# A change to a kernel

A Trainium2 kernel in Tile. Each change is traced through the code before it is run; then its result is given, and at the end why.

## The inputs

From the reference program:

~~~python
kernel_name = 'mk_adj_preln_d4_adj_64_70db6f'
~~~

The reference program's inputs, by name, type and shape:

~~~text
x: float32 [4096, 64]
adj: float32 [4096, 4096]
L0_gnn_intent_embeds: float32 [4096, 32]
L0_gnn_W_sp: float32 [6, 64, 32]
L0_gnn_a_sp: float32 [6, 64]
L0_gnn_W_int: float32 [2, 64, 32]
L0_gnn_a_int: float32 [2, 64]
L0_gnn_W_out: float32 [256, 64]
L0_gnn_a_out: float32 [128]
L1_gnn_r: float32 [1]
L1_gnn_w_att: float32 [128, 1]
L1_gnn_b_att: float32 [1]
L2_gnn_W: float32 [128, 64]
L2_gnn_b: float32 [64]
L3_gnn_weight: float32 [64, 64]
L3_gnn_bias: float32 [64]
~~~

## The kernel

This version passes the check below. Parts that the changes do not touch are left out, as marked.

~~~python
# ... lines 1 to 4 stand in the diff
from concourse import bass_isa, mybir
from concourse.masks import make_identity
from concourse._compat import with_exitstack
F32 = mybir.dt.float32
BF16 = mybir.dt.bfloat16
F16 = mybir.dt.float16
F8 = mybir.dt.float8e4
I32 = mybir.dt.int32
I8 = mybir.dt.int8
I16 = mybir.dt.int16
U8 = mybir.dt.uint8
# ... lines 16 to 18 left out
PSUM = bass.MemoryType.PSUM
DRAM = bass.MemoryType.DRAM
RMAX = bass_isa.ReduceOp.max
P = 128
N = 4096
NB = N // P
D = 64
G = 512
NG = N // G
GB = G // P
JT = 4
NQ = NB // JT
# ... lines 31 to 51 left out
HW = N // 2
NS = HW // G
HB = NB // 2
# ... lines 55 to 58 left out
LO = float(1 << 11)
DVE_STEP = 6
SPREAD = 18.0
# ... lines 62 to 83 left out
):
    nc = tc.nc
    NH, F, O = W_sp.shape[0] + W_int.shape[0], W_sp.shape[1], W_sp.shape[2]
# ... lines 87 to 91 left out
    HO = NH * O
    D1 = D + 1
    cpool = ctx.enter_context(tc.tile_pool(name="const", bufs=1))
    npool = ctx.enter_context(tc.tile_pool(name="nodes", bufs=1))
    spool = ctx.enter_context(tc.tile_pool(name="small", bufs=2))
# ... lines 97 to 99 left out
    ones = cpool.tile([P, P], F32, name="ones")
# ... lines 101 to 120 left out
    def over(col, width):
        return col.unsqueeze(2).to_broadcast([P, col.shape[1], width])
    def small(name, width=NB):
        return spool.tile([P, width], F32, name=name, tag=name)
    def layernorm_relu():
        with tc.tile_pool(name="ln", bufs=1) as wide:
# ... lines 127 to 140 left out
    def transpose_to(dst, src, cols, pool, engine_copy):
        ps = pool.tile([P, G], F32, name="tr", tag="misc")
        for b, s in enumerate(src):
            nc.tensor.transpose(ps[:cols, b * P : (b + 1) * P], s, ident)
        engine_copy(dst, ps[:cols, : len(src) * P])
    def row_of(cols, pool):
        ps = pool.tile([P, G], F32, name="row", tag="misc")
# ... lines 148 to 157 left out
        ps = ps_pool.tile([P, GB, width], F32, name="sumsT", tag="misc")
# ... lines 159 to 213 left out
        lp = l0.enter_context(tc.tile_pool(name="l0", bufs=1))
# ... lines 215 to 237 left out
            ps_acc = ha.enter_context(tc.tile_pool(name="ps_acc", bufs=6, space=PSUM))
# ... lines 239 to 331 left out
                    ps_acc.tile([P, G], F32, name=f"acc{k}", tag="acc") for k in range(NH // 2)
# ... lines 333 to 422 left out
        lp = l1.enter_context(tc.tile_pool(name="l1", bufs=1))
        wide = l1.enter_context(tc.tile_pool(name="l1wide", bufs=2))
        work = l1.enter_context(tc.tile_pool(name="l1work", bufs=3))
        ps_acc = l1.enter_context(tc.tile_pool(name="ps_vacc", bufs=2, space=PSUM))
        ps_dist = l1.enter_context(tc.tile_pool(name="ps_dist", bufs=2, space=PSUM))
        ps = l1.enter_context(tc.tile_pool(name="ps_l1", bufs=2, space=PSUM))
# ... lines 429 to 531 left out
                            pn = ps_dist.tile([P, G], F32, name="pn", tag="pn")
                            nc.tensor.matmul(pn, lhsT=LDn[:, js], rhs=XA[:, gi], start=True, stop=True)
                            pd = ps_dist.tile([P, G], F32, name="pd", tag="pd")
# ... lines 535 to 611 left out
        lp = l2.enter_context(tc.tile_pool(name="l2", bufs=1))
        work = l2.enter_context(tc.tile_pool(name="l2work", bufs=2))
        ps_acc = l2.enter_context(tc.tile_pool(name="ps_nacc", bufs=2, space=PSUM))
        ps = l2.enter_context(tc.tile_pool(name="ps_l2", bufs=3, space=PSUM))
        w2 = lp.tile([2 * D, D], F32, name="w2")
        nc.gpsimd.dma_start(w2, W2)
        b2t = lp.tile([P, D], F32, name="b2t")
# ... lines 619 to 623 left out
            acc = ps_acc.tile([D1, G], F32, name="nacc", tag="nacc")
# ... lines 625 to 636 left out
            cat = work.tile([P, GB, 2 * D], F32, name="cat", tag="cat")
# ... lines 638 to 640 left out
            cT = work.tile([P, G], F32, name="cT", tag="cT")
            transpose_to(cT, [cat[:, b, :] for b in range(GB)], P, ps, nc.scalar.copy)
            pz = ps.tile([P, GB, D], F32, name="pz", tag="misc")
# ... lines 644 to 647 left out
            zt = work.tile([P, GB, D], F32, name="zt", tag="zt")
# ... lines 649 to 652 left out
            sq = work.tile([P, GB, D], F32, name="sq2", tag="sq2")
# ... lines 654 to 663 left out
    with ExitStack() as l3:
        lp = l3.enter_context(tc.tile_pool(name="l3", bufs=1))
        work = l3.enter_context(tc.tile_pool(name="l3work", bufs=3))
        ps_acc = l3.enter_context(tc.tile_pool(name="ps_sacc", bufs=2, space=PSUM))
        ps = l3.enter_context(tc.tile_pool(name="ps_l3", bufs=2, space=PSUM))
# ... lines 669 to 673 left out
        aft = lp.tile([P, P], F32, name="aft")
# ... lines 675 to 683 left out
        after = lp.tile([P, P], BF16, name="after")
# ... lines 685 to 690 left out
        for g in range(NG):
# ... lines 692 to 695 left out
            pz = ps.tile([P, GB, D], F32, name="psup", tag="misc")
# ... lines 697 to 701 left out
        for g in range(NG):
            acc = ps_acc.tile([D, G], F32, name="sacc", tag="sacc")
            later = None
            for q in reversed(range(NQ)):
                at = load_adj(g, q)
                m = work.tile([P, JT, G], BF16, name="m3", tag="m3")
# ... lines 708 to 768 left out
):
    nc = tc.nc
    NH, F, O = W_sp.shape[0] + W_int.shape[0], W_sp.shape[1], W_sp.shape[2]
# ... lines 772 to 776 left out
    HO = NH * O
# ... lines 778 to 781 left out
    cpool = ctx.enter_context(tc.tile_pool(name="const", bufs=1))
    npool = ctx.enter_context(tc.tile_pool(name="nodes", bufs=1))
    spool = ctx.enter_context(tc.tile_pool(name="small", bufs=2))
# ... lines 785 to 787 left out
    ones = cpool.tile([P, P], F32, name="ones")
# ... lines 789 to 791 left out
    def const(value, name):
        t = consts[:, len(const_names) : len(const_names) + 1]
        const_names.append(name)
# ... lines 795 to 803 left out
    x = npool.tile([P, NB, D], F32, name="x")
    halves = [slice(b, b + NB // 2) for b in range(0, NB, NB // 2)]
    def load_x(form="(b p) f -> p b f"):
        for bs in halves:
# ... lines 808 to 814 stand in the diff
            t,
            adjT[q * JT * P : (q + 1) * JT * P, g * G : (g + 1) * G].rearrange(
                "(t p) i -> p t i", p=P
# ... lines 818 to 821 left out
    def in_order():
# ... lines 823 to 825 left out
        start = next(k for k in reversed(range(len(traced))) if traced[k] is mark) + 1
# ... lines 827 to 838 left out
                last[i.engine] = i
    def over(col, width):
        return col.unsqueeze(2).to_broadcast([P, col.shape[1], width])
# ... lines 842 to 854 stand in the diff
    def norm_steps(bs, wide, tag, act=True):
        nb = bs.stop - bs.start
        hb = h[:, bs]
        mean = small("ln_mean", NB // 2)[:, 0:nb]
        nc.vector.tensor_reduce(mean, x[:, bs], AX.X, ALU.add)
        yield False
        nc.vector.tensor_scalar(mean, mean, 1.0 / D, None, ALU.mult)
        nc.vector.tensor_tensor(hb, x[:, bs], over(mean, D), ALU.subtract)
        yield False
        sq = wide.tile([P, nb, D], F32, name="ln_sq", tag=tag)
        if act:
            nc.scalar.activation(sq, hb, AF.Square)
        else:
            nc.vector.tensor_tensor(sq, hb, hb, ALU.mult)
        yield act
        var = small("ln_var", NB // 2)[:, 0:nb]
        nc.vector.tensor_reduce(var, sq, AX.X, ALU.add)
        nc.scalar.activation(var, var, AF.Sqrt, bias=eps_t, scale=1.0 / D)
        yield True
        nc.vector.reciprocal(var, var)
        nc.vector.scalar_tensor_tensor(hb, hb, 0.0, over(var, D), ALU.max, ALU.mult)
        yield False
    def layernorm_relu(pool=None, tag="wide"):
        with ExitStack() as ln:
            wide = pool or ln.enter_context(tc.tile_pool(name="ln", bufs=2))
# ... lines 880 to 882 left out
    def transpose_to(dst, src, cols, pool, engine_copy):
        ps = pool.tile([P, G], F32, name="tr", tag="misc")
        for b, s in enumerate(src):
            nc.tensor.transpose(ps[:cols, b * P : (b + 1) * P], s, ident)
        engine_copy(dst, ps[:cols, : len(src) * P])
    def row_of(cols, pool):
        ps = pool.tile([P, G], F32, name="row", tag="misc")
# ... lines 890 to 899 left out
        ps = ps_pool.tile([P, GB, width], F32, name="sumsT", tag="misc")
# ... lines 901 to 913 left out
    with ExitStack() as l0:
        lp = l0.enter_context(tc.tile_pool(name="l0", bufs=1))
# ... lines 916 to 983 left out
        mask_d = [
            [dram.tile([P, JT, HW], U8, name=f"edges{q}_{hf}") for hf in range(2)]
            for q in range(NQ)
        ]
# ... lines 988 to 1034 left out
        def split_edges(pool, srow, negs, edges, n, step=DVE_STEP, others=True, bufs=2):
# ... lines 1036 to 1164 left out
            rows = spool.tile([P, 1], F32, name="rows")
# ... lines 1166 to 1208 left out
                pzs = [work.tile([P, NB // 2, O], F32, name="pz", tag="pz") for _ in halves]
# ... lines 1210 to 1260 left out
        with ExitStack() as ha:
            hp = ha.enter_context(tc.tile_pool(name="heads", bufs=2))
# ... lines 1263 to 1265 left out
            ps_acc = ha.enter_context(tc.tile_pool(name="ps_acc", bufs=1, space=PSUM))
# ... lines 1267 to 1290 left out
            for hf in range(2):
# ... lines 1292 to 1300 left out
                for hd in range(NH):
# ... lines 1302 to 1320 left out
                    if hf == 0 and hd + 1 < NH:
                        zt = free[hd % 2]
# ... lines 1323 to 1355 left out
                    for j0 in range(0, NB, 2):
# ... lines 1357 to 1362 left out
                        edges = mres[q][:, t0 : t0 + 2, :]
# ... lines 1364 to 1396 left out
                        for i, j in enumerate(range(j0, j0 + 2)):
# ... lines 1398 to 1414 left out
                            if first:
                                with behind(sums):
                                    add_up(
                                        dm,
                                        YD[:, j].rearrange("p c h -> p (c h)"),
                                        lambda k, q=q, j=j: mres[q].bitcast(F8)[
                                            :, j % JT, k * G : (k + 1) * G
# ... lines 1422 to 1425 left out
                        if j0 == 0 and not first:
                            inside([False])
                        if hf == 0 and hd > 0 and j0 % (NB // 2) == 8 and later:
                            transfers_after(B.bitcast(U8)[0:1, 0, 0:4], *later.pop(0))
                        if hf == 0 and first and j0 // 2 < NB // 4:
                            with behind(sums, *done_at):
                                other_products(j0 // 2)
                        if hf == 0 and first and j0 == NB // 2:
                            load_products(zt, hd + 1)
                        if j0 >= (NB // 2 + 4 if first else NB // 2 - 4):
# ... lines 1436 to 1444 stand in the diff
                        nc.vector.tensor_scalar(em4, dsum, 0.0, None, ALU.is_equal)
                        pf = ps.tile([P, GB, NS, NH], F32, name="pf", tag="misc")
                        for b in range(GB):
# ... lines 1448 to 1454 left out
                        for k in range(NS):
# ... lines 1456 to 1460 left out
                        nc.vector.tensor_tensor(
                            fme, fme, emh.unsqueeze(1).to_broadcast([P, NH, HB]), ALU.add
# ... lines 1463 to 1472 left out
                    ev = by_g
# ... lines 1474 to 1478 left out
                    else:
                        nc.scalar.copy(ev[:, 1, :], accB)
                    nc.scalar.copy(ev[:, 2, :], accC)
                    def finish_unit(hf=hf, hd=hd, ev=ev, fme=fme):
                        wh = wn[:, hf * HB : (hf + 1) * HB, hd]
                        num = x.rearrange("p b d -> p (b d)").rearrange("p (b c) -> p b c", b=HB)
                        nm = work.tile([P, HB, O], F32, name="nm", tag="nm")
                        rd = work.tile([P, HB], F32, name="rd", tag="rd", bufs=2)
                        def by_block(s):
                            pt = ps.tile([P, GB, NS, O], F32, name="pt", tag="misc")
                            for b in range(GB):
                                nc.tensor.transpose(
                                    pt[:, b].rearrange("p k o -> p (k o)"),
                                    ev[:, s, b * P : (b + 1) * P],
                                    ident,
                                )
                            return pt
                        def grouped(t):
# ... lines 1497 to 1518 stand in the diff
                        ng = by_g[:, 3].rearrange("p (b o) -> p b o", o=O)
                        nc.scalar.activation(ng, nm, AF.Relu, scale=-1.0)
                        nc.scalar.activation(ng, ng, AF.Exp, scale=-1.0)
                        nc.vector.scalar_tensor_tensor(
                            num[:, :, (hd % 4) * O : (hd % 4 + 1) * O], ng, -1.0, nm, ALU.add, ALU.max
                        )
                        if hd % 4 < 3:
# ... lines 1526 to 1535 stand in the diff
                                    pw[:, b, :],
                                    lhsT=hT[:, b * P : (b + 1) * P],
                                    rhs=rho[:, c, :],
                                    start=True,
                                    stop=True,
                                )
                            ws = who[:, hf * HB + bq * GB : hf * HB + (bq + 1) * GB, :]
                            if c == 0:
# ... lines 1544 to 1551 stand in the diff
        lq = ctx.enter_context(tc.tile_pool(name="l1", bufs=1))
        KX = 8
        KA = D + KX
# ... lines 1555 to 1557 left out
        nc.gpsimd.dma_start(rt, r_in.unsqueeze(0).to_broadcast([P, 1]))
        nc.vector.scalar_tensor_tensor(rabs, rt, -1.0, rt, ALU.mult, ALU.max)
        nc.vector.reciprocal(sqc, rabs)
        nc.vector.tensor_tensor(cc, rt, rt, ALU.mult)
        nc.vector.reciprocal(cc, cc)
# ... lines 1563 to 1592 left out
        MOV = lq.tile([P, N], BF16, name="MOV")
# ... lines 1594 to 1665 left out
        def layer1_sides(bs, ps, aug):
            for b0 in range(bs.start, bs.stop, OB):
                sides = (XC, C_XL, P), (LC, C_XH, P), (XH, C_XH2, KA), (LH, C_XH3, KA)
                for i, (dst, c, cols) in enumerate(sides):
                    pt = ps.tile([P, OB * P], F16, name="trd", tag="misc")
# ... lines 1671 to 1677 left out
        def layer1_scores(work, ps):
# ... lines 1679 to 1690 left out
            rows = work.tile([3 * NB, P], BF16, name="prows", bufs=1)
# ... lines 1692 to 1695 left out
        HO2 = N // 4
        NK = HO2 // G
        OB = HO2 // P
        with ExitStack() as ob:
            hp = ob.enter_context(tc.tile_pool(name="outatt", bufs=1))
            work = ob.enter_context(tc.tile_pool(name="owork", bufs=2))
            ps_acc = ob.enter_context(tc.tile_pool(name="ps_oacc", bufs=6, space=PSUM))
# ... lines 1703 to 1735 left out
            m3 = spool.tile([P, 4], F32, name="m3")
# ... lines 1737 to 1741 left out
            with in_order():
# ... lines 1743 to 1754 left out
                m3 = col_maxs(m3, 4, "omax", hp)
# ... lines 1756 to 1764 left out
                def parts(g, i):
# ... lines 1766 to 1768 left out
                    pz = work.tile([P, NB // 4, D], F32, name="pzo", tag="pzo")
# ... lines 1770 to 1793 left out
                nc.vector.tensor_scalar(
                    wno, who[:, :, D], m3[:, 0:1], EXP_CAP, ALU.add, ALU.min
# ... lines 1796 to 1799 left out
                pss = ps.tile([P, D], F32, name="psso", tag="misc")
                nc.tensor.matmul(pss, lhsT=ones, rhs=wsum, start=True, stop=True)
                mean = hp.tile([P, NK, D], F32, name="omean")
                nc.vector.tensor_scalar(mean[:, 0], pss, Qo, 1.0 / N, ALU.mult, ALU.mult)
# ... lines 1804 to 1808 left out
                nc.scalar.copy(meano[:, :, 0, :], mean)
                nc.vector.tensor_tensor(
                    meano[:, :, 1, :], mean, meano[:, :, 0, :], ALU.subtract
# ... lines 1812 to 1818 stand in the diff
                YC.rearrange("p (n i) s d -> p n i (s d)", i=2)[:, 1::4],
                -1.0,
                None,
                ALU.mult,
            )
            def finish_unit(u, evs):
                evD, evB, evC = evs[0], evs[1 : 1 + NK], evs[1 + NK :]
                w2 = wno[:, u * OB : (u + 1) * OB].rearrange("p (k b) -> p b k", k=NK)
                pd = ps.tile([P, GB, 3, NK], F32, name="pdo", tag="misc")
                for b in range(GB):
                    nc.tensor.matmul(
                        pd[:, b].rearrange("p i k -> p (i k)"),
                        lhsT=evD[:, b * P : (b + 1) * P],
                        rhs=fold_4.rearrange("p i k -> p (i k)"),
                        start=True,
                        stop=True,
                    )
                rd = work.tile([P, GB, NK], F32, name="rdo", tag="rdo")
                dk = work.tile([P, GB, NK], F32, name="dko", tag="dko")
                nc.vector.tensor_scalar(rd, pd[:, :, 2], 0.0, VAL, ALU.is_equal, ALU.mult)
                nc.vector.tensor_tensor(rd, rd, pd[:, :, 2], ALU.add)
                nc.vector.tensor_tensor(dk, pd[:, :, 0], w2, ALU.mult)
                nc.vector.tensor_tensor(dk, dk, pd[:, :, 1], ALU.subtract)
                nc.vector.tensor_tensor(dk, dk, rd, ALU.add)
                nc.vector.tensor_scalar(dk, dk, 1e-30, None, ALU.max)
                nc.vector.reciprocal(dk, dk)
                nc.vector.tensor_scalar(dk, dk, Mo, None, ALU.mult)
                for k in range(NK):
                    nm = work.tile([P, GB, D], F32, name="nmo", tag="nmo")
                    for ev, fold, first in ((evB[k], fold_3, True), (evC[k], fold_1, False)):
                        pn = ps.tile([P, GB, D], F32, name="pno", tag="misc")
                        for b in range(GB):
                            nc.tensor.matmul(
                                pn[:, b, :],
                                lhsT=ev[:, b * P : (b + 1) * P],
                                rhs=fold,
                                start=True,
                                stop=True,
                            )
                        if first:
                            nc.vector.tensor_tensor(nm, pn, over(w2[:, :, k], D), ALU.mult)
                        else:
                            nc.vector.tensor_tensor(nm, nm, pn, ALU.add)
                    nc.vector.tensor_tensor(nm, nm, over(dk[:, :, k], D), ALU.mult)
                    nc.scalar.activation(nm, nm, AF.Tanh)
                    b0 = u * OB + k * GB
                    xg = x[:, b0 : b0 + GB, :]
                    nc.vector.tensor_tensor(xg, xg, nm, ALU.add)
            pending = None
            for u in range(4):
                us = slice(u * HO2, (u + 1) * HO2)
                hs = slice((u % 2) * HO2, (u % 2 + 1) * HO2)
                accB, accC = (
                    [ps_acc.tile([P, G], F32, name="acco", tag="acc") for _ in range(NK)]
# ... lines 1873 to 1875 left out
                for q in range(NQ):
# ... lines 1877 to 1884 left out
                    for t in range(0, JT, 2):
                        j0 = q * JT + t
                        edges = m[:, t : t + 2, :]
# ... lines 1888 to 1925 left out
                    if q == 0 and pending:
                        finish_unit(*pending)
                        beside = layer1_nodes(slice((u - 1) * OB, u * OB), work, aug)
                        pending = None
# ... lines 1930 to 1938 left out
                for k in range(NK):
                    ev = work.tile([P, G], F32, name="evB", tag="evB", bufs=NK)
# ... lines 1941 to 1991 left out
    def pairs_fast(es, VT):
# ... lines 1993 to 2001 left out
        work = es.enter_context(tc.tile_pool(name="pfwork", bufs=2))
# ... lines 2003 to 2006 left out
        edges, sig, far, accs, squares = {}, {}, {}, {}, {}
        with ExitStack() as ss:
            ps_u = ss.enter_context(tc.tile_pool(name="ps_u", bufs=2, space=PSUM))
            ps_l = ss.enter_context(tc.tile_pool(name="ps_l", bufs=2, space=PSUM))
# ... lines 2011 to 2027 left out
                    pl = ps_l.tile([P, G], F32, name="pl", tag="pl")
# ... lines 2029 to 2046 left out
                pu = ps_u.tile([P, G], F32, name="pu", tag="pu")
# ... lines 2048 to 2167 left out
    def finish_steps(bs, VQ, VT, fold_v, pabs, f, f2, kp, pf, ac2, wide, ps):
# ... lines 2169 to 2174 left out
        for g in range(bs.start // GB, bs.stop // GB):
            pt = ps.tile([P, GB, D1], F32, name="pvt", tag="misc")
# ... lines 2177 to 2244 left out
        yield from norm_steps(bs, wide, "fat")
    VALH = float(1 << 12)
    VBITS = 128.0
    def layers_fast(es, wide, *sums):
        HO2 = N // 4
        NK = HO2 // G
        cp = es.enter_context(tc.tile_pool(name="lconst", bufs=1))
        ids = ident.rearrange("p (q c) -> p q c", q=4)
        qsel = cp.tile([P, 4], F32, name="qsel")
        nc.vector.tensor_reduce(qsel, ids, AX.X, ALU.add)
        bsel = cp.tile([P, NB], F32, name="bsel")
        nc.vector.tensor_reduce(bsel, ids.rearrange("p q c -> p c q"), AX.X, ALU.add)
        fold_h = cp.tile([P, D], F32, name="fold_h")
# ... lines 2258 to 2271 stand in the diff
        nc.gpsimd.dma_start(b3t, b3.unsqueeze(0).to_broadcast([P, D]))
        sel = lp.tile([P, NB * O], BF16, name="sel")
        nc.gpsimd.memset(sel, 0.0)
        nc.gpsimd.memset(sel[:, :: O + 1], 1.0)
        HH, SS = (
            t.rearrange("p (b s d) -> p b s d", s=2, d=D)
            for t in (XA_all.bitcast(F16)[:, 0:N], XA_all.bitcast(F16)[:, N:])
        )
        aft = lp.tile([P, P], F32, name="aftf")
        nc.gpsimd.affine_select(
            out=aft,
            in_=ones,
            pattern=[[-1, P]],
            compare_op=ALU.is_gt,
            fill=0.0,
# ... lines 2287 to 2293 stand in the diff
            hs = wide.tile([P, QB, D], F32, name="hs", tag="fat")
            nc.scalar.activation(HH[:, bs, 0, :], h[:, bs], AF.Copy, scale=VALH)
            yield True
            ready.append(
                nc.vector.scalar_tensor_tensor(
                    hs, h[:, bs], VALH, HH[:, bs, 0, :], ALU.mult, ALU.subtract
                )
            )
            nc.scalar.activation(HH[:, bs, 1, :], hs, AF.Copy, scale=LO)
        quarters = [nodes(slice(b, b + QB)) for b in range(0, NB, QB)]
        with in_order():
            for quarter, after in zip(quarters, quarters[1:] + [iter(())]):
                most = 7
                for wait in quarter:
                    for _ in range(min(2, most) if wait else 0):
                        next(after, None)
                        most -= 1
        def not_before_nodes():
            return tc.issue_after(ready[-1].ins)
        with not_before_nodes():
            lat = lp.tile([P, P], BF16, name="lat")
            nc.vector.memset(lat, 0.0)
# ... lines 2316 to 2321 stand in the diff
                tri, ident, MAX_NEIGH * VBITS, aft, ALU.mult, ALU.add
            )
            blk = LD_all.bitcast(BF16)[:, 0 : NB * P].rearrange("p (b c) -> p b c", c=P)
            nc.vector.tensor_scalar(blk, over(bsel, P), -VBITS, None, ALU.mult)
            wsq = lp.tile([D, D], F32, name="wsq3")
            nc.vector.tensor_tensor(wsq, w3, w3, ALU.mult)
            pm3 = ps.tile([P, D], F32, name="pm3", tag="misc")
            nc.tensor.matmul(pm3, lhsT=ones[0:D, :], rhs=wsq, start=True, stop=True)
# ... lines 2330 to 2333 left out
            Q3 = lp.tile([P, 1], F32, name="Q3")
            nc.vector.reciprocal(Q3, M3)
            nc.vector.tensor_scalar(w3, w3, Q3[0:D], VAL, ALU.mult, ALU.mult)
# ... lines 2337 to 2443 stand in the diff
            pvs = {ik: ps_v.tile([P, G], F32, name="pv", tag="pv") for ik in both}
            for i, k in both:
                r = ((u + i) % 2 * NK + k) * O
                nc.tensor.matmul(
                    pvs[i, k],
                    lhsT=blk[r : r + O, j0 + i, :],
                    rhs=(late, late_x)[i][r : r + O, u // 2, :],
                    start=True,
                    stop=False,
                )
            for i, k in both:
# ... lines 2455 to 2470 stand in the diff
            return w
        def add_up(u, j0, w):
            if j0 == 0:
                accs[u] = [ps_acc.tile([P, G], F32, name="sacc", tag="sacc") for _ in range(NK)]
            for i, j in enumerate(range(j0, j0 + 2)):
                for k in range(NK):
                    nc.tensor.matmul(
                        accs[u][k],
                        lhsT=SS[:, j].rearrange("p s d -> p (s d)"),
# ... lines 2480 to 2483 left out
            if j0 + 2 < NB:
                return None
            ev = work.tile([P, NK, G], F32, name="ev3", tag="ev3")
            for k, acc in enumerate(accs.pop(u)):
                (nc.vector.tensor_copy if k else nc.scalar.copy)(ev[:, k, :], acc)
            return u, ev
        def bring(u, ev):
            for k in range(NK):
                b0 = (u * NK + k) * GB
                pn = ps.tile([P, GB, D], F32, name="pn3", tag="misc")
                for b in range(GB):
                    nc.tensor.matmul(
                        pn[:, b, :],
                        lhsT=ev[:, k, b * P : (b + 1) * P],
# ... lines 2498 to 2502 left out
                nc.vector.tensor_tensor(og, pn, x[:, b0 : b0 + GB, :], ALU.add)
                nc.sync.dma_start(
                    out[b0 * P : (b0 + GB) * P, :].rearrange("(b p) f -> p b f", p=P), og
                )
# ... lines 2507 to 2523 stand in the diff
                ready, last = done, (u, j0, w)
            nc.vector.tensor_reduce(bad[:, 0:1], bad, AX.X, ALU.add)
            bring(*add_up(*last))
        assert next(todo, None) is None
    with tc.If(general == 0):
        with ExitStack() as es:
            vp = es.enter_context(tc.tile_pool(name="vq", bufs=1))
            wide = es.enter_context(tc.tile_pool(name="finwide", bufs=2))
            VT = vp.tile([P, N], F32, name="VT")
# ... lines 2533 to 2584 left out
def kernel(**inputs):
# ... lines 2586 to 2592 left out
    for name in _INS:
# ... lines 2594 to 2596 left out
        args.append(nc.dram_tensor(f"in_{name}_dram", a.shape, _mybir.dt.from_np(a.dtype), kind="ExternalInput").ap())
    for i, (shape, dtype) in enumerate(_OUTS):
        dt = _mybir.dt.from_np(_np.dtype(dtype))
        args.append(nc.dram_tensor(f"out_{i}_dram", shape, dt, kind="ExternalOutput").ap())
# ... lines 2601 to 2605 left out
~~~

## The check

Each version is built for the chip and then run in the instruction-level simulator with its race detector on. The run must end, and the outputs must be finite and agree with the reference within bounds. A version can fail by a data race, a semaphore race, a deadlock, NaN or inf, wrong values, a read of memory that it has not written, or a refusal by the build. The simulator fills memory that was never written with NaN and refuses most reads of bytes that still belong to an earlier tile. Tile gives a tile its slot at its first write; tiles of one tag take their slots in the order in which the code first writes them, while other ready work may be reordered; a deadlock over slots is found when the kernel is built. The race detector takes semaphore waits and drains, with what follows from them, as order. Queue order serves between TensorE's matmuls and transposes, except in the row-tile case below; on another engine it does not order a compute instruction's write after an earlier compute instruction's read, whatever the distance. It also counts as data races, when nothing orders them, two engines on one PSUM bank and 32-partition quadrant, reads included; two matmuls from different row tiles of one tiling mode into one bank and quadrant; and two Pool instructions in which different Q7 cores both read or both write the same 16 partitions, the cores being counted from each operand's start partition. A wait on an engine's compute instruction covers its earlier compute instructions. Most reads of SBUF or PSUM bytes last written under another tensor's name are refused, padding included.

## Change 1, to the kernel above

~~~diff
--- before.py
+++ after.py
@@ -1,4 +1,5 @@
 import math
+from itertools import zip_longest
 from contextlib import ExitStack, contextmanager
 import concourse.bass as bass
 import concourse.tile as tile
@@ -808,7 +809,7 @@
             nc.sync.dma_start(x[:, bs], x_in.rearrange(form, p=P)[:, bs])
     load_x("(p b) f -> p b f")
     h = npool.tile([P, NB, D], F32, name="h")
-    bad = npool.tile([P, 2 * NB + 2], F32, name="bad")
+    bad = npool.tile([P, 3 * NB + 2], F32, name="bad")
     def load_adj(apool, g, q):
         t = apool.tile([P, JT, G], F32, name="adj", tag="adj")
         nc.sync.dma_start(
@@ -842,13 +843,13 @@
     def load_rows(pool, c):
         raw = pool.tile([P, HW], F32, name="raw", tag="raw", bufs=2)
         nc.sync.dma_start(raw, adjT[c % NB * P : (c % NB + 1) * P, c // NB * HW : (c // NB + 1) * HW])
-        return raw, c
+        return raw
+    def check_rows(raw, at):
+        nc.vector.scalar_tensor_tensor(
+            raw, raw, 0.0, raw, ALU.is_gt, ALU.not_equal, accum_out=bad[:, at : at + 1]
+        )
     def count_odd(pool, c):
-        check_rows(*load_rows(pool, c))
-    def check_rows(raw, c):
-        nc.vector.scalar_tensor_tensor(
-            raw, raw, 0.0, raw, ALU.is_gt, ALU.not_equal, accum_out=bad[:, c : c + 1]
-        )
+        check_rows(load_rows(pool, c), c)
     todo = iter(range(2 * NB))
     def small(name, width=NB):
         return spool.tile([P, width], F32, name=name, tag=name)
@@ -1436,9 +1437,8 @@
                             with behind(*done_at):
                                 for _ in range(2 if first else 1):
                                     next(coming, None)
-                        if j0 == 2 and pending:
-                            pending()
-                            pending = None
+                        if j0 >= 2 and pending:
+                            next(pending, None)
                     if first:
                         dsum = by_g[:, 3]
                         nc.scalar.copy(dsum, dm)
@@ -1497,22 +1497,23 @@
                             return t.rearrange("p (k b) -> p b k", b=GB)
                         nmg = nm.rearrange("p (k b) o -> p b k o", b=GB)
                         whg = grouped(wh)
-                        pt = by_block(0)
+                        pt, pt1 = by_block(0), by_block(1)
                         rd2 = work.tile([P, HB], F32, name="rd2", tag="rd2")
                         nc.vector.tensor_reduce(grouped(rd), pt[:, :, :, 0:3], AX.X, ALU.add)
                         nc.vector.tensor_reduce(grouped(rd2), pt[:, :, :, 3:6], AX.X, ALU.add)
+                        nc.vector.tensor_tensor(
+                            nmg, pt1, whg.unsqueeze(3).to_broadcast([P, GB, NS, O]), ALU.mult
+                        )
+                        yield
+                        pt = by_block(2)
                         nc.vector.tensor_tensor(rd, rd, wh, ALU.mult)
                         nc.vector.tensor_tensor(rd, rd, rd2, ALU.subtract)
                         nc.vector.tensor_tensor(rd, rd, fme[:, hd], ALU.add)
                         nc.vector.tensor_scalar(rd, rd, 1e-30, None, ALU.max)
                         nc.vector.reciprocal(rd, rd)
                         nc.vector.tensor_scalar(rd, rd, Mh[:, hd : hd + 1], None, ALU.mult)
-                        pt = by_block(1)
-                        nc.vector.tensor_tensor(
-                            nmg, pt, whg.unsqueeze(3).to_broadcast([P, GB, NS, O]), ALU.mult
-                        )
-                        pt = by_block(2)
                         nc.vector.tensor_tensor(nmg, nmg, pt, ALU.add)
+                        yield
                         nc.vector.tensor_tensor(
                             nm, nm, rd.unsqueeze(2).to_broadcast([P, HB, O]), ALU.mult
                         )
@@ -1526,10 +1527,12 @@
                             return
                         c = hd // 4
                         for bq in range(NS):
+                            yield
                             hT = by_g[:, 3]
                             transpose_to(
                                 hT, [num[:, bq * GB + b, :] for b in range(GB)], P, ps, nc.scalar.copy
                             )
+                            yield
                             pw = ps.tile([P, GB, D + 2], F32, name="pwho", tag="misc")
                             for b in range(GB):
                                 nc.tensor.matmul(
@@ -1544,8 +1547,9 @@
                                 nc.vector.tensor_copy(ws, pw)
                             else:
                                 nc.vector.tensor_tensor(ws, ws, pw, ALU.add)
-                    pending = finish_unit
-            pending()
+                    pending = finish_unit()
+            for _ in pending:
+                pass
         ea.close()
         load_x()
         l0.close()
@@ -1812,7 +1816,7 @@
                 )
                 sp = spool.tile([P, 1], F32, name="spo")
                 nc.vector.tensor_tensor(sp, m3[:, 0:1], m3[:, 1:2], ALU.add)
-                nc.vector.tensor_scalar(bad[:, 2 * NB + 1 :], sp, SPREAD, None, ALU.is_gt)
+                nc.vector.tensor_scalar(bad[:, 2 * NB + 1 : 2 * NB + 2], sp, SPREAD, None, ALU.is_gt)
             YCn = hp.tile([P, NB // 8, 2, 2 * D], F16, name="YCn")
             prepared = nc.vector.tensor_scalar(
                 YCn,
@@ -2258,14 +2262,20 @@
         nc.vector.scalar_tensor_tensor(
             fold_h, ident[:, D:], 1.0 / LO, ident[:, 0:D], ALU.mult, ALU.add
         )
-        cnt16 = cp.tile([P, 2, G], BF16, name="cnt16")
+        cnt16 = cp.tile([P, G], BF16, name="cnt16")
         ps = es.enter_context(tc.tile_pool(name="ps_l23", bufs=2, space=PSUM))
         lp = es.enter_context(tc.tile_pool(name="l2f", bufs=1))
         work = es.enter_context(tc.tile_pool(name="l2fwork", bufs=2))
-        w2 = lp.tile([2 * D, D], F32, name="w2f")
-        nc.gpsimd.dma_start(w2, W2)
-        b2t = lp.tile([P, D], F32, name="b2f")
-        nc.gpsimd.dma_start(b2t, b2.unsqueeze(0).to_broadcast([P, D]))
+        w2 = lp.tile([D + 1, 2 * D], F32, name="w2f")
+        nc.gpsimd.memset(w2[D : D + 1, :], 0.0)
+        nc.gpsimd.dma_start(w2[0:D, 0:D], W2[0:D, :])
+        nc.gpsimd.dma_start(w2[0:D, D:], W2[D : 2 * D, :])
+        nc.gpsimd.dma_start(w2[D : D + 1, 0:D], b2.unsqueeze(0))
+        w2e = lp.tile([P, D], F32, name="w2e")
+        for i, unit in enumerate((1.0 / VALH, 1.0 / (LO * VALH))):
+            half = w2e[i * D : (i + 1) * D, :]
+            nc.gpsimd.dma_start(half, W2[D : 2 * D, :])
+            nc.gpsimd.tensor_scalar(half, half, unit, None, ALU.mult)
         w3 = lp.tile([D, D], F32, name="w3f")
         nc.gpsimd.dma_start(w3, W3)
         b3t = lp.tile([P, D], F32, name="b3f")
@@ -2287,7 +2297,7 @@
             base=0,
             channel_multiplier=1,
         )
-        ready, valued = [], []
+        ready = []
         QB = NB // 4
         def nodes(bs):
             yield from finish_steps(bs, *sums, wide, ps)
@@ -2316,6 +2326,10 @@
             for q in range(4):
                 qs = slice(q * O, (q + 1) * O)
                 nc.vector.tensor_copy(lat[qs, qs], aft[qs, qs])
+            lat_all = lp.tile([P, O], BF16, name="lat_all")
+            for q in range(4):
+                qs = slice(q * O, (q + 1) * O)
+                nc.vector.tensor_copy(lat_all[qs], aft[qs, qs])
             nc.vector.tensor_scalar(aft, aft, -VBITS, None, ALU.mult)
             tri = lp.tile([P, P], BF16, name="tri")
             nc.vector.scalar_tensor_tensor(
@@ -2337,107 +2351,181 @@
             fold_3 = lp.tile([P, D], F32, name="fold_3f")
             nc.vector.tensor_scalar(fold_3, fold_h, M3, 2.0**27 / VAL, ALU.mult, ALU.mult)
         late, late_x = (lp.tile([P, 2, G], BF16, name=n) for n in ("late", "late_x"))
+        hT2 = lp.tile([D + 1, N], F32, name="hT2")
+        nc.gpsimd.memset(hT2[D : D + 1, :], 1.0)
+        for b0 in range(0, NB, GB):
+            transpose_to(
+                hT2[0:D, b0 * P : (b0 + GB) * P],
+                [h[:, b, :] for b in range(b0, b0 + GB)],
+                D,
+                ps,
+                nc.scalar.copy,
+            )
         def layer2_group(b0, part, deg):
             bs = slice(b0, b0 + GB)
-            hg = h[:, bs, :]
-            pn = ps.tile([P, GB, D], F32, name="pnf", tag="misc")
+            pz = ps.tile([P, GB, 2 * D], F32, name="pz", tag="misc")
             for b in range(GB):
+                c = (b0 + b) * P
                 nc.tensor.matmul(
-                    pn[:, b, :], lhsT=part[:, b * P : (b + 1) * P], rhs=fold_h, start=True, stop=True
-                )
-            cat = work.tile([P, GB, 2 * D], F32, name="cat", tag="cat")
-            nc.gpsimd.tensor_copy(cat[:, :, 0:D], hg)
-            nc.vector.scalar_tensor_tensor(cat[:, :, D:], pn, 1.0 / VALH, hg, ALU.mult, ALU.add)
-            nc.vector.tensor_tensor(cat[:, :, D:], cat[:, :, D:], over(deg, D), ALU.mult)
-            cT = work.tile([P, G], F32, name="cT", tag="cT")
-            transpose_to(cT, [cat[:, b, :] for b in range(GB)], P, ps, nc.scalar.copy)
-            pz = ps.tile([P, GB, D], F32, name="pz", tag="misc")
-            for b in range(GB):
+                    pz[:, b, :], lhsT=hT2[:, c : c + P], rhs=w2, start=True, stop=False
+                )
                 nc.tensor.matmul(
-                    pz[:, b, :], lhsT=cT[:, b * P : (b + 1) * P], rhs=w2, start=True, stop=True
-                )
+                    pz[:, b, D:],
+                    lhsT=part[:, b * P : (b + 1) * P],
+                    rhs=w2e,
+                    start=False,
+                    stop=True,
+                )
+            yield
             zt = work.tile([P, GB, D], F32, name="zt", tag="zt")
-            nc.vector.tensor_tensor(zt, pz, b2t.unsqueeze(1).to_broadcast([P, GB, D]), ALU.add)
+            nc.vector.tensor_tensor(zt, pz[:, :, D:], over(deg, D), ALU.mult)
+            nc.vector.tensor_tensor(zt, zt, pz[:, :, 0:D], ALU.add)
             nc.scalar.activation(zt, zt, AF.Relu)
             sq = work.tile([P, GB, D], F32, name="sq2", tag="sq2")
             nc.scalar.activation(sq, zt, AF.Square)
+            yield
             nrm = small("nrm", GB)
             nc.vector.tensor_reduce(nrm, sq, AX.X, ALU.add)
             nc.vector.tensor_scalar(nrm, nrm, 1e-24, None, ALU.max)
             nc.scalar.activation(nrm, nrm, AF.Sqrt)
+            yield
             nc.vector.reciprocal(nrm, nrm)
             nc.vector.tensor_tensor(zt, zt, over(nrm, D), ALU.mult)
             xg = x[:, bs, :]
             nc.vector.tensor_tensor(xg, xg, zt, ALU.add)
-            for _ in norm_steps(bs, work, "sq2"):
-                pass
+            yield
+            for wait in norm_steps(bs, work, "sq2"):
+                if wait:
+                    yield
             hT = work.tile([D, G], F32, name="hT3", tag="hT3")
             transpose_to(hT, [h[:, b, :] for b in range(b0, b0 + GB)], D, ps, nc.scalar.copy)
+            yield
             pu = ps.tile([P, GB, D], F32, name="psup", tag="misc")
             for b in range(GB):
                 nc.tensor.matmul(
                     pu[:, b, :], lhsT=hT[:, b * P : (b + 1) * P], rhs=w3, start=True, stop=True
                 )
             nc.scalar.copy(SS[:, bs, 0, :], pu)
+            yield
             lo = work.tile([P, GB, D], F32, name="lo3", tag="lo3")
-            valued.append(nc.vector.tensor_tensor(lo, pu, SS[:, bs, 0, :], ALU.subtract))
+            nc.vector.tensor_tensor(lo, pu, SS[:, bs, 0, :], ALU.subtract)
             nc.scalar.activation(SS[:, bs, 1, :], lo, AF.Copy, scale=LO)
             nc.gpsimd.tensor_tensor(xg, xg, b3t.unsqueeze(1).to_broadcast([P, GB, D]), ALU.add)
+        def rows_of_edges(width):
+            m = work.tile([P, JT * HW], U8, name="m2", tag="m2", bufs=3)
+            return m.rearrange("p (t i) -> p t i", i=width)
+        def in_turn(one, other):
+            for _ in zip_longest(one, other):
+                pass
+        def in_turn_all(*groups):
+            for pair in zip(groups[::2], groups[1::2]):
+                in_turn(*pair)
+        def rank_rows(pl, hf):
+            nc.vector.tensor_scalar(late[:, hf], pl, VBITS, None, ALU.min)
+            for lo, hi in ((slice(0, D), slice(D, P)), (slice(D, P), slice(0, D))):
+                nc.vector.tensor_scalar(late_x[lo, hf], pl[hi], VBITS, None, ALU.min)
         with tc.tile_pool(name="ps_nacc", bufs=6, space=PSUM) as ps_acc:
-            for hf in range(2):
-                accs = [ps_acc.tile([P, G], F32, name="nacc", tag="nacc") for _ in range(NS)]
-                dc = ps_acc.tile([P, G], F32, name="dc", tag="nacc")
+            accs = [ps_acc.tile([P, G], F32, name="nacc", tag="nacc") for _ in range(NS)]
+            dc = ps_acc.tile([P, G], F32, name="dc", tag="nacc")
+            for q in range(NQ):
+                m = rows_of_edges(HW)
+                nc.sync.dma_start(m, mask_d[q][0])
+                m8 = m.bitcast(F8)
+                for t in range(JT):
+                    j = q * JT + t
+                    for k in range(NS):
+                        nc.tensor.matmul(
+                            accs[k],
+                            lhsT=HH[:, j].rearrange("p s d -> p (s d)"),
+                            rhs=m8[:, t, k * G : (k + 1) * G],
+                            start=(j == 0),
+                            stop=(j == NB - 1),
+                        )
+                for t in range(JT):
+                    j = q * JT + t
+                    for k in range(NS):
+                        nc.tensor.matmul(
+                            dc[k * O : (k + 1) * O, :],
+                            lhsT=sel[:, j * O : (j + 1) * O],
+                            rhs=m8[:, t, k * G : (k + 1) * G],
+                            start=(j == 0),
+                            stop=(j == NB - 1),
+                        )
+            cf = work.tile([P, G], F32, name="cf", tag="cf")
+            nc.vector.tensor_copy(cf, dc)
+            nc.gpsimd.tensor_copy(cnt16, cf)
+            ev = [work.tile([P, G], F32, name="ev2", tag="ev2", bufs=NS) for _ in range(NS)]
+            for k in range(NS):
+                (nc.vector.tensor_copy if k % 2 else nc.scalar.copy)(ev[k], accs[k])
+            pl = ps.tile([P, G], F32, name="plate", tag="misc")
+            nc.tensor.matmul(pl, lhsT=lat, rhs=cnt16, start=True, stop=True)
+            rank_rows(pl, 0)
+            pd = ps.tile([P, GB, NS], F32, name="pdeg", tag="misc")
+            for b in range(GB):
+                nc.tensor.matmul(
+                    pd[:, b], lhsT=cf[:, b * P : (b + 1) * P], rhs=qsel, start=True, stop=True
+                )
+            deg = work.tile([P, NS, GB], F32, name="degf", tag="degf")
+            nc.vector.tensor_scalar(deg.rearrange("p q b -> p b q"), pd, 1.0, 1.0, ALU.add, ALU.max)
+            nc.vector.reciprocal(deg, deg)
+            in_turn_all(*(layer2_group(g * GB, ev[g], deg[:, g, :]) for g in range(NS)))
+            pl = ps_acc.tile([P, G], F32, name="plate1", tag="nacc")
+            def segment(k):
+                acc, dc = (ps_acc.tile([P, G], F32, name=n, tag="nacc") for n in ("nacc", "dc"))
+                m8 = [rows_of_edges(G).bitcast(F8) for _ in range(2)]
                 for q in range(NQ):
-                    m = work.tile([P, JT, HW], U8, name="m2", tag="m2", bufs=3)
-                    nc.sync.dma_start(m, mask_d[q][hf])
-                    m8 = m.bitcast(F8)
-                    for t in range(JT):
-                        j = q * JT + t
-                        for k in range(NS):
-                            nc.tensor.matmul(
-                                accs[k],
-                                lhsT=HH[:, j].rearrange("p s d -> p (s d)"),
-                                rhs=m8[:, t, k * G : (k + 1) * G],
-                                start=(j == 0),
-                                stop=(j == NB - 1),
-                            )
-                    for t in range(JT):
-                        j = q * JT + t
-                        for k in range(NS):
-                            nc.tensor.matmul(
-                                dc[k * O : (k + 1) * O, :],
-                                lhsT=sel[:, j * O : (j + 1) * O],
-                                rhs=m8[:, t, k * G : (k + 1) * G],
-                                start=(j == 0),
-                                stop=(j == NB - 1),
-                            )
+                    t = q * JT % HB
+                    nc.sync.dma_start(
+                        m8[q * JT // HB][:, t : t + JT],
+                        mask_d[q][1][:, :, k * G : (k + 1) * G].bitcast(F8),
+                    )
+                for j in range(NB):
+                    nc.tensor.matmul(
+                        acc,
+                        lhsT=HH[:, j].rearrange("p s d -> p (s d)"),
+                        rhs=m8[j // HB][:, j % HB],
+                        start=(j == 0),
+                        stop=(j == NB - 1),
+                    )
+                for j in range(NB):
+                    r = j % NS
+                    nc.tensor.matmul(
+                        dc[r * O : (r + 1) * O, :],
+                        lhsT=sel[:, j * O : (j + 1) * O],
+                        rhs=m8[j // HB][:, j % HB],
+                        start=(j < NS),
+                        stop=(j >= NB - NS),
+                    )
                 cf = work.tile([P, G], F32, name="cf", tag="cf")
                 nc.vector.tensor_copy(cf, dc)
-                nc.gpsimd.tensor_copy(cnt16[:, hf], cf)
-                ev = work.tile([P, NS, G], F32, name="ev2", tag="ev2", bufs=1)
-                for k in range(NS):
-                    (nc.vector.tensor_copy if k % 2 else nc.scalar.copy)(ev[:, k, :], accs[k])
-                pd = ps.tile([P, GB, NS], F32, name="pdeg", tag="misc")
+                c16 = work.tile([P, G], BF16, name="c16", tag="c16")
+                nc.gpsimd.tensor_copy(c16, cf)
+                ev = work.tile([P, G], F32, name="ev2", tag="ev2", bufs=NS)
+                nc.scalar.copy(ev, acc)
+                nc.tensor.matmul(
+                    pl[k * O : (k + 1) * O, :], lhsT=lat_all, rhs=c16, start=True, stop=True
+                )
+                pd = ps.tile([P, GB], F32, name="pdeg1", tag="misc")
                 for b in range(GB):
                     nc.tensor.matmul(
-                        pd[:, b], lhsT=cf[:, b * P : (b + 1) * P], rhs=qsel, start=True, stop=True
-                    )
-                deg = work.tile([P, NS, GB], F32, name="degf", tag="degf")
-                nc.vector.tensor_scalar(
-                    deg.rearrange("p q b -> p b q"), pd, 1.0, 1.0, ALU.add, ALU.max
-                )
+                        pd[:, b : b + 1],
+                        lhsT=cf[:, b * P : (b + 1) * P],
+                        rhs=ones[:, 0:1],
+                        start=True,
+                        stop=True,
+                    )
+                deg = small("deg1", GB)
+                nc.vector.tensor_scalar(deg, pd, 1.0, 1.0, ALU.add, ALU.max)
                 nc.vector.reciprocal(deg, deg)
-                for g in range(NS):
-                    layer2_group(hf * HB + g * GB, ev[:, g, :], deg[:, g, :])
-                pl = ps.tile([P, G], F32, name="plate", tag="misc")
-                nc.tensor.matmul(pl, lhsT=lat, rhs=cnt16[:, hf], start=True, stop=True)
-                nc.vector.tensor_scalar(late[:, hf], pl, VBITS, None, ALU.min)
-                for lo, hi in ((slice(0, D), slice(D, P)), (slice(D, P), slice(0, D))):
-                    nc.vector.tensor_scalar(late_x[lo, hf], pl[hi], VBITS, None, ALU.min)
+                return layer2_group(HB + k * GB, ev, deg)
+            for k in range(0, NS, 2):
+                in_turn(segment(k), segment(k + 1))
+            rank_rows(pl, 1)
         ps_acc = es.enter_context(tc.tile_pool(name="ps_sacc", bufs=2, space=PSUM))
         ps_v = es.enter_context(tc.tile_pool(name="ps_v", bufs=4, space=PSUM))
         PAIRS = NB // 2
         rows = load_rows(work, next(todo))
+        at = 2 * NB + 2
         edges, accs, last, ready = None, {}, None, None
         both = [(i, k) for i in range(2) for k in range(NK)]
         def ranks(u, j0):
@@ -2455,16 +2543,16 @@
                 nc.tensor.matmul(
                     pvs[i, k],
                     lhsT=tri,
-                    rhs=edges[:, j0 % JT + i, k * G : (k + 1) * G].bitcast(F8),
+                    rhs=edges[:, j0 % (2 * JT) + i, k * G : (k + 1) * G].bitcast(F8),
                     start=False,
                     stop=True,
                 )
             return pvs
-        def clamp(pvs, alone):
+        def clamp(pvs, most):
             w = work.tile([P, 2, HO2], I16, name="w3b", tag="w3b")
             for i, k in both:
                 wk = w[:, i, k * G : (k + 1) * G]
-                if k or alone:
+                if k or most and i:
                     nc.scalar.activation(wk, pvs[i, k], AF.Relu)
                 else:
                     nc.vector.tensor_scalar(wk, pvs[i, k], 0.0, None, ALU.max)
@@ -2507,17 +2595,22 @@
         with in_order():
             for n in range(4 * PAIRS):
                 u, j0 = n // PAIRS, n % PAIRS * 2
-                if j0 % JT == 0:
+                if j0 % (2 * JT) == 0:
                     q, c = j0 // JT, u % 2 * HO2
-                    edges = work.tile([P, JT, HO2], U8, name="m3", tag="m3", bufs=3)
-                    nc.sync.dma_start(edges, mask_d[q][u // 2][:, :, c : c + HO2])
+                    edges = rows_of_edges(HO2)
+                    for i in range(2):
+                        nc.sync.dma_start(
+                            edges[:, i * JT : (i + 1) * JT],
+                            mask_d[q + i][u // 2][:, :, c : c + HO2],
+                        )
                 pvs = ranks(u, j0)
-                w = clamp(pvs, n % 4 == 2)
-                if n % 4 == 2:
-                    check_rows(*rows)
-                    rows = (next(todo, None),)
-                    if rows[0] is not None:
-                        rows = load_rows(work, rows[0])
+                checks = n % 2
+                w = clamp(pvs, checks)
+                if checks:
+                    c = n % 4 // 2 * (HW // 2)
+                    check_rows(rows[:, c : c + HW // 2], at + n // 2)
+                    if c and n + 1 < 4 * PAIRS:
+                        rows = load_rows(work, next(todo))
                 done = add_up(*last) if last else None
                 if ready:
                     bring(*ready)
~~~

### Trace

1. Hunks in order.
- `zip_longest` is imported.
- `bad` grows from 66 to 98 columns (`3 * NB + 2`).
- `load_rows` returns only `raw`, and `check_rows` takes a column `at`.
- `finish_unit` becomes a generator, stepped from `j0 >= 2`; it holds `pt` and `pt1` (tag misc) together.
- The spread flag's slice is bounded to column 65.
- `cnt16` is halved. `w2` becomes [65, 128]; `w2e`, `lat_all` and `hT2` are new.
- Layer 2 uses one `pz` bank with two matmuls per block. Its second half runs by 512-column `segment`s with tags nacc, m2, ev2, cf and c16.
- The last loop shares tag m2 and checks half rows at columns 66 and up.

2. Does `finish_unit` run out before its data is replaced? With N = 4096, HW = 2048 and NS = 4. A unit with `hd % 4 < 3` meets two yields. One with `hd % 4 == 3` meets 2 + 4·2 = 10, so it needs 11 calls. The j0 loop gives 15 (j0 = 2, 4, ..., 30), and the unit ends at j0 = 22. `ev` is evacuated only after the j0 loop, and `fme`, `hf` and `hd` are default arguments. After exhaustion `next(pending, None)` is harmless. The last unit is drained by `for _ in pending: pass`.

3. Two `pt` tiles at once: each is [P, 4, 4, 32] F32 = 2048 B, one bank. The two reduces and the multiply that read them precede the yield, so nothing is held across it. If `ps` had a single slot (its line is left out), `pt1` would only wait for the reduces of `pt`, which do not need `pt1`. No cycle follows.

4. `by_g[:, 3]` as `hT` across a yield: the transpose's copy writes it, and the matmul of the following step reads it. The other visible users are `ng` in the same generator and `dsum` after the loop. Program order is kept.

5. `bad` columns: `at + n // 2` runs from 66 + 0 to 66 + 31 = 97, inside 98. Sixteen chunks remain at this stage: one load before the loop and fifteen at n = 3, 7, ..., 59. Both old and new counts meet the assertion. The old calls wrote columns 48 to 63 from these chunks; the new ones do not. `tensor_reduce(bad[:, 0:1], bad, ...)` still reads all 98. Were columns 48 to 63 written by anything else? No printed line clears `bad`; an initial memset could stand in the lines left out. This stays open: NaN if there is none.

6. SBUF in bytes per partition. Added: `hT2` 16384, c16 2·1024, `w2` 256, `bad` 128, `lat_all` 64, and deg1 a few. Removed: cat 4096, cT 4096, m3 3·4096 = 12288, `cnt16` 1024. ev2 stays 4·2048 = 8192. The balance is about -2.5 KiB.

7. PSUM: misc 2 + nacc 6 = 8 banks. First writes on nacc go four accs, dc, then segment 0's acc, dc, pl, then segment 1's acc, dc. The seventh waits for `accs[0]`, which is released by its evacuation. Later `pl` holds one slot and two segments hold four. Nothing waits on a later first write.

8. m2 has three slots and a segment uses two. Segment 1's second tile waits for segment 0's first, freed by segment 0's own matmuls. ev2 has four slots; segment 0's takes the slot that `in_turn_all` has finished with. zt, sq2, hT3, nrm and deg1 have two, and only two groups interleave. `pz` A and B hold both misc slots across a yield, and each is freed by its own `zt` multiply and add.

9. `pz` sums: the first matmul writes 128 columns with start=True, and the second adds columns D: with start=False. The Trainium skill's PSUM page says a starting matmul clears bits, not data, over the bank. Block b + 1 starts only after block b has both parts, so no partial sum is lost. The contraction of 65 partitions starts at partition 0, as does that of 128.

10. Values: `w2` rows 0–63 hold both halves of W2, row 64 holds b2 then zeros, and `hT2` row 64 is ones. `w2e` scales by 1/VALH and 1/(LO·VALH), matching HH's two parts. (h@W2b + part@w2e)·deg + h@W2a + b2 equals the old product. `hT2` is filled before `norm_steps` changes `h`, and `HH` is its own copy.

11. Segment ranks: dc quadrant r starts at j = r < 4 and ends at j = 28 + r. The rows of the four quadrants sum in `lat_all`, whose 32-row blocks repeat the strict order of `aft`, copied before `aft` is scaled. `pl[k * O : ...]` lands in quadrant k as before. Counts are at most 128, exact in BF16. `pdeg1` sums all rows against ones.

12. The last loop: `edges` is [P, 8, 1024], filled by two DMAs for q and q + 1. Index `j0 % 8 + i` stays below 8. The view by `HW` is [P, 4, 2048] and the one by `G` is [P, 16, 512]; all have 8192 bytes.

13. Pool: `memset(w2[D : D + 1, :])`, `memset(hT2[D : D + 1, :])` and the second `half` start at partition 64. Counted from there, core 0 serves partitions 64–79, while in `memset(sel, 0.0)` core 4 does. The GPSIMD page of the Trainium skill says consecutive Pool instructions are no barrier between cores. Does a wait stand between them? The second `half` waits on its DMA, but no printed dependency orders `sel` after it. Waits placed by the scheduler cannot be seen, so this too stays open.

14. Weighing: slots, banks, space, loop counts and arithmetic close. Two places stay open: the unwritten columns 48–63 if nothing clears `bad`, and the Pool instructions starting at partition 64. The first rests on an unseen initial write and the second on unseen waits. The riskiest new access that does close is the split accumulation in `pz`, closed by finishing block b before the next `start=True`. The forecast leans narrowly to a pass, with a Pool race or NaN from `bad` as the likeliest failures.

Verdict before the run: it passes the check (chance of passing: 52 in 100).

### Result

The version read memory that it had not written, or went out of bounds.

~~~text
RuntimeError: Attempt to read data for sbuf tensor bad_89 (id: 12) accessed memory that's partially uninitialized
~~~

## Trying a fix

Step 5 found this fault: `bad_89` is the `bad` tile, and "partially uninitialized" fits its columns 48 to 63, so no left-out line clears them. The final `tensor_reduce` needs zeros there; one memset at the allocation supplies them, whichever columns stay unused.

~~~diff
--- before.py
+++ after.py
@@ -811,4 +811,5 @@
     h = npool.tile([P, NB, D], F32, name="h")
     bad = npool.tile([P, 3 * NB + 2], F32, name="bad")
+    nc.vector.memset(bad, 0.0)
     def load_adj(apool, g, q):
         t = apool.tile([P, JT, G], F32, name="adj", tag="adj")
~~~

The memset writes all 98 columns before any count, and Tile orders later writes of the same bytes after it. Zero is neutral in the sum, while all 64 chunks are still counted, 16 of them as halves in columns 66 to 97. No space is added. The remaining risk is a fault hidden until now, chiefly the Pool instructions that start at partition 64, or wrong values in layer 2. A pass is the likelier outcome. Chance of passing: 77 in 100.

The patched version passed the check.

The patched version passed, so the unwritten read of `bad` is gone; it was not run on a chip. The memset cures the fault: the unused columns add a defined zero. It keeps the whole change and gives up one safeguard: a count lost later would now read as zero instead of being refused. It also clears columns that are written anyway; clearing 48 to 63 alone would do by the code, though no run tested that.

## Why change 1 failed

The deciding rule, in the check, is that a version fails by a read of memory that it has not written. A reduction over a whole buffer therefore needs a writer for each of its columns.

Before the change, `check_rows(*rows)` put each late chunk's count in the chunk's own column, so columns 48 to 63 were filled without any clear.

A chip would sum whatever those 16 columns held into the count of odd entries. How the count is used is left out, and the effect on the output was not run.

The trace in hindsight. Step 5 reached the place and left it open: "no printed line clears `bad`; an initial memset could stand in the lines left out". Step 14 then leaned to a pass. A pass needed that memset, although the printed code argued against it. The passing width `2 * NB + 2` is 64 chunk columns plus two, of which the spread flag fills column 65, so nothing printed called for a clear there. The change enlarges `bad` and adds no clear beside it. Step 5 also expected NaN, whereas the check refused the unwritten read itself.

The Pool suspicion of step 13, offered as a second likely fault, stays in the patched version: the patch touches none of those lines, and that version passed. This shows that the checker did not object and settles nothing about a chip.

Step 6 omits `w2e` (256 bytes added) and `b2t` (256 removed). They cancel, so about -2.5 KiB stands.

To carry over. When a change moves results to new columns of a buffer that is later read whole, by a reduction or otherwise, list the writer of every column in the range read, the abandoned ones included. Do not presume a clear that the passing code had no need of.
